# A change to a kernel

A Trainium2 kernel in raw Bass. Each change is traced through the code before it is run; then its result is given, and at the end why.

## The inputs

From the reference program:

~~~python
kernel_name = 'mk_seq_postln_d1_jaxref_r8_f17f9a'
_drawn_inputs = setup_inputs
def setup_inputs(seed: int=0):
    np.random.seed(seed)
    _w = jnp.asarray
    def _L0_attn_setup():
        import jax, jax.numpy as jnp
        import numpy as np
        H, KV, HD, HID = (32, 8, 128, 512)
        THETA, FACTOR, HI_FF, LO_FF, ORIG_MAX = (500000.0, 8.0, 4.0, 1.0, 1024)
        def _llama3_inv_freq():
            inv = 1.0 / THETA ** (np.arange(0, HD, 2, dtype=np.float64) / HD)
            wavelen = 2.0 * np.pi / inv
            low_wl = ORIG_MAX / LO_FF
            high_wl = ORIG_MAX / HI_FF
            smooth = (ORIG_MAX / wavelen - LO_FF) / (HI_FF - LO_FF)
            scaled = np.where(wavelen > low_wl, inv / FACTOR, inv)
            mid = (wavelen <= low_wl) & (wavelen >= high_wl)
            scaled = np.where(mid, (1 - smooth) * inv / FACTOR + smooth * inv, scaled)
            return scaled.astype(np.float32)
        def _rope_cos_sin(T):
            inv = _llama3_inv_freq()
            pos = np.arange(T, dtype=np.float32)
            freqs = pos[:, None] * inv[None, :]
            emb = np.concatenate([freqs, freqs], axis=-1)
            return (jnp.asarray(np.cos(emb)), jnp.asarray(np.sin(emb)))
        def _rotate_half(x):
            x1, x2 = jnp.split(x, 2, axis=-1)
            return jnp.concatenate([-x2, x1], axis=-1)
        key = jax.random.key(seed)
        ks = jax.random.split(key, 5)
        s = 1.0 / np.sqrt(HID)
        return {'x': jax.random.normal(ks[0], (1, 256, HID), jnp.float32), 'wq': jax.random.normal(ks[1], (HID, H * HD), jnp.float32) * s, 'wk': jax.random.normal(ks[2], (HID, KV * HD), jnp.float32) * s, 'wv': jax.random.normal(ks[3], (HID, KV * HD), jnp.float32) * s, 'wo': jax.random.normal(ks[4], (H * HD, HID), jnp.float32) * s}
    _L0_attn_in = _L0_attn_setup()
    def _L0_ffn_setup():
        import jax, jax.numpy as jnp
        import numpy as np
        RMS_EPS = 1e-05
        key = jax.random.key(seed)
        k1, k2, k3, k4 = jax.random.split(key, 4)
        B, S, H, I = (1, 256, 512, 1792)
        x = jax.random.normal(k1, (B, S, H), dtype=jnp.float32)
        ln_w = jnp.ones((H,), dtype=jnp.float32)
        gate_w = jax.random.normal(k2, (I, H), dtype=jnp.float32) * 0.02
        up_w = jax.random.normal(k3, (I, H), dtype=jnp.float32) * 0.02
        down_w = jax.random.normal(k4, (H, I), dtype=jnp.float32) * 0.02
        return {'x': x, 'ln_w': ln_w, 'gate_w': gate_w, 'up_w': up_w, 'down_w': down_w}
    _L0_ffn_in = _L0_ffn_setup()
    _d = {'L0_attn_x': _L0_attn_in['x'], 'L0_attn_wq': _L0_attn_in['wq'], 'L0_attn_wk': _L0_attn_in['wk'], 'L0_attn_wv': _L0_attn_in['wv'], 'L0_attn_wo': _L0_attn_in['wo'], 'L0_ffn_ln_w': _L0_ffn_in['ln_w'], 'L0_ffn_gate_w': _L0_ffn_in['gate_w'], 'L0_ffn_up_w': _L0_ffn_in['up_w'], 'L0_ffn_down_w': _L0_ffn_in['down_w']}
    _x0 = _d['L0_attn_x']
    _d['L0_attn_x'] = jax.random.normal(jax.random.fold_in(jax.random.key(seed), 1), (1, 1024, 512), dtype=_x0.dtype)
    del _x0
    return _d
def setup_inputs(seed=0):
    import zlib
    import numpy as np
    out = dict(_drawn_inputs(seed))
    spreads = {'L0_ffn_ln_w': (1.0, 0.2)}
    factors = {}
    for name, (base, spread) in spreads.items():
        noise = np.random.default_rng([zlib.crc32(name.encode()), seed]).standard_normal(out[name].shape)
        drawn = base * np.exp(spread * noise) if base else spread * noise
        out[name] = jnp.asarray(drawn.astype(out[name].dtype))
    for name, factor in factors.items():
        out[name] = (out[name] * factor).astype(out[name].dtype)
    return out
~~~

## The kernel

This version passes the check below. Parts that the changes do not touch are left out, as marked.

~~~python
from contextlib import ExitStack
import concourse.bass as bass
from concourse import mybir
F32 = mybir.dt.float32
F32R = mybir.dt.float32r
BF16 = mybir.dt.bfloat16
ALU = mybir.AluOpType
ACT = mybir.ActivationFunctionType
AX = mybir.AxisListType
P = 128
HEADS, KV_HEADS, HD = 32, 8, 128
T, HID, INTER = 1024, 512, 1792
REP = HEADS // KV_HEADS
NT = T // P
NC = HID // P
HALF = T // 2
HT = NT // 2
GROUPS = KV_HEADS
PAIRS = INTER // (2 * P)
LN_EPS = 1e-5
RMS_EPS = 1e-5
SCALAR_TILES = NT - 1
EARLY_TILES = 2
WARM_UP = 9
MASKED = 3.0e38
QB = P // 4
PITCH = (4, 7)
# ... lines 28 to 34 stand in the diff
        "head": REP, "pt0": REP * 2, "pt1": REP * 3,
        "x": REP * 4 + 6,
        "copy": REP * 2 + 4,
        "split": REP * 2 + 2,
        "y": REP * NT,
        "rope": REP * 2 + 2,
        "rot0": REP + 1, "rot1": REP + 1,
        "product": REP * 4 + 4,
        "recip": REP * 2,
        "pv0": REP, "pv1": REP,
        "wq": REP, "wo": REP, "wkv": 2,
        "stats": 0,
    }
    def __init__(self):
        self.n = dict.fromkeys(self.PER, 0)
        self.marks = {}
        self.group = 0
    def __getitem__(self, kind):
        return self.n[kind] + self.PER[kind] * self.group
    def at(self, kind, local):
        return local + self.PER[kind] * self.group
    def mark(self, name, kind):
        self.marks[name] = (kind, self.n[kind])
    def marked(self, name):
        return self.at(*self.marks[name])
    def add(self, kind, count=1):
        self.n[kind] += count
    def enter(self, group):
        self.group = group
    def leave(self, iterations):
        self.group = 0
        for kind, per in self.PER.items():
            self.n[kind] += per * (iterations - 1)
        for name, (kind, local) in self.marks.items():
            self.marks[name] = (kind, local + self.PER[kind] * (iterations - 1))
def products(kind, half):
# ... lines 71 to 105 stand in the diff
    width = P * (i + 1)
    if width <= 512:
        return [(0, 0, width)]
    return [(0, 0, width // 2), (512, width // 2, width // 2)]
def layer_kernel(nc, x, x_t, wq, wk, wv, wo, ln_w, gate_t, up_t, down_t, cos_t, sin_t, out):
    x_v = x.rearrange("b (i p) d -> p (b i) d", p=P)
    out_v = out.rearrange("b (i p) d -> p (b i) d", p=P)
    wq_v = wq.rearrange("(c p) n -> p c n", p=P)
    wk_v = wk.rearrange("(c p) n -> p c n", p=P)
    wv_v = wv.rearrange("(c p) n -> p c n", p=P)
    ln_w_v = ln_w.rearrange("(c p) -> p c", p=P)
    x_t_v = x_t.rearrange("(c p) t -> p c t", p=P)
    gate_v = gate_t.rearrange("(c p) i -> p c i", p=P)
    up_v = up_t.rearrange("(c p) i -> p c i", p=P)
    down_v = down_t.rearrange("(n p) k -> p n k", p=P)
    with ExitStack() as ctx:
        def sb(name, shape, dt=F32):
# ... lines 123 to 126 left out
        xT_hi, xT_lo = sb("xT_hi", [NC, T], F32R), sb("xT_lo", [NC, T], F32R)
# ... lines 128 to 136 left out
        wq_raw, wq_hi, wq_lo = sb("wq_raw", [NC, HD]), sb("wq_hi", [NC, HD], F32R), sb("wq_lo", [NC, HD], F32R)
        wkvo_raw = sb("wkvo_raw", [NC, HD])
        wkv_hi, wkv_lo = sb("wkv_hi", [NC, HD], F32R), sb("wkv_lo", [NC, HD], F32R)
        wo_hi, wo_lo = sb("wo_hi", [2, HID], F32R), sb("wo_lo", [2, HID], F32R)
# ... lines 141 to 145 left out
        ln_w_sb = sb("ln_w_sb", [NC])
# ... lines 147 to 152 left out
        def flat(tensor):
            dims = "abc"[:len(tensor.shape) - 1]
            return tensor[:] if len(dims) == 1 else tensor[:].rearrange(f"p {' '.join(dims)} -> p ({' '.join(dims)})")
        def part(tensor, at, shape):
            size = shape[0] * shape[1]
            return flat(tensor)[:, at:at + size].rearrange("p (a b) -> p a b", b=shape[1])
        gT = [part(t, 0, (NC, 2 * P)) for t in (Q_hi, Q_lo)]
        uT = [part(t, T, (NC, 2 * P)) for t in (K_hi, K_lo)]
        dT = [part(t, 0, (2, HID)) for t in (K_hi, K_lo)]
        act = [part(t[0], 0, (2, T)) for t in (PT_hi, PT_lo)]
        gate_raw, up_raw = part(turned[0], 0, (NC, 2 * P)), part(cos_sb, 0, (NC, 2 * P))
        nx = [flat(turned[1])[:, k * HID:(k + 1) * HID] for k in range(NT - 1)] + [sin_sb[:, 0:HID]]
        down_raw = part(probs, 0, (2, HID))
        xT_raw = part(y, 0, (NC, T))
# ... lines 167 to 169 left out
        xbank = [[S[:, c // 2, (c % 2) * HALF:(c % 2 + 1) * HALF] for c in range(NC)],
                 [ACC[:, c] for c in range(NC)]]
        def of_tiles(tensor, tiles, key=None):
            half, first, count = tiles[0] // HT, tiles[0] % HT, len(tiles)
            units = tensor[half][:].rearrange("p a (n i) -> p a n i", i=QB)
            if key is not None:
                at = first * PITCH[half] + key
                return units[:, :, at:at + (count - 1) * PITCH[half] + 1:PITCH[half], :]
            rows, at = tiles[-1] + 1, first * PITCH[half]
            if count == 1:
                return units[:, :, at:at + rows, :].rearrange("p a r i -> p a (r i)")
            whole = units[:, :, at:at + count * PITCH[half], :].rearrange("p a (u r) i -> p a u (r i)", u=count)
# ... lines 182 to 188 left out
        wq_in, wkv_in, wo_in = sem("wq_in"), sem("wkv_in"), sem("wo_in")
# ... lines 190 to 206 left out
        split_done = sem("split_done")
# ... lines 208 to 214 left out
        rope_lo_done = sem("rope_lo_done")
# ... lines 216 to 235 left out
        def _(sp):
            sp.dma_start(wq_raw[:], wq_v[:, :, 0:HD]).then_inc(wq_in, 16)
            for arrived, (half, begin, end) in zip(x_t_in, X_PARTS):
                if (half, begin) == (1, 0):
                    sp.dma_start(wkvo_raw[:], wk_v[:, :, 0:HD]).then_inc(wkv_in, 16)
# ... lines 241 to 245 left out
            sp.dma_start(wkvo_raw[:], wv_v[:, :, 0:HD]).then_inc(wkv_in, 16)
            def load_wq(h):
                sp.wait_ge(wq_done, h)
                sp.dma_start(wq_raw[:], wq_v[:, :, bass.ds(h * HD, HD)]).then_inc(wq_in, 16)
            def load_wo(h, before, count):
                sp.wait_ge(before, count)
                wo_rows = wo[bass.ds(h * HD, HD), :].rearrange("p (c n) -> p c n", c=NC)
                sp.dma_start(wkvo_raw[:], wo_rows).then_inc(wo_in, 16)
            n = Tally()
            def rotate():
                r, h = n.n["rope"] % 2, HD // 2
# ... lines 257 to 260 left out
                n.add("rope")
            def turn_over(k):
                half, tiles = SENT[k][0] // HT, SENT[k]
                cols = slice(tiles[0] % HT * PITCH[half] * QB, (tiles[-1] % HT * PITCH[half] + tiles[-1] + 1) * QB)
# ... lines 265 to 267 left out
            def step(j, i, last=False):
                n.add("tile")
                for k, tiles in enumerate(SENT):
                    if tiles[-1] == i:
                        sp.wait_ge(turn_done, n["tile"])
                        turn_over(k)
                for kind, half, _ in finished(j, i, last):
                    n.add("x")
                    if kind in "qk":
                        rotate()
                    n.add("copy", kind == "v")
            for u, (kind, _) in enumerate(START):
                n.add("x")
                if kind in "qk":
                    rotate()
                n.add("copy", kind == "v")
                if u == 0:
                    load_wq(1)
            load_wq(2)
            sp.wait_ge(xt_lo_done, 2 * NC)
            sp.dma_start(y[:], x_v).then_inc(x_in, 16)
            for j, i in FIRST_HEAD:
                if i == 5:
                    load_wo(0, wkv_done, 2)
                step(j, i)
                if i == 1:
                    with nc.allow_non_contiguous_dma(reason="512 words, once"):
                        sp.dma_start(ln_w_sb[:], ln_w_v).then_inc(ln_w_in, 16)
            with sp.Fori(0, GROUPS - 1) as g:
                n.enter(g)
                for j, i in LOOP_STEPS:
                    if i == 1 and j in (1, 3):
                        sp.wait_ge(wo_done, g * REP + j)
                        w_v = wk_v if j == 1 else wv_v
                        sp.dma_start(wkvo_raw[:], w_v[:, :, bass.ds(g * HD + HD, HD)]).then_inc(wkv_in, 16)
                    if i == 0:
                        load_wq(g * REP + (j + 2))
                    if i == 5:
                        load_wo(g * REP + j, *((wkv_done, g * 2 + (3 + j // 2)) if j % 2 else (wo_done, g * REP + j)))
                    step(j, i)
            n.leave(GROUPS - 1)
            for j, i in LAST_STEPS:
                if i == 0 and j + 2 < REP:
                    load_wq((GROUPS - 1) * REP + j + 2)
                if i == 5:
                    load_wo((GROUPS - 1) * REP + j, wo_done, (GROUPS - 1) * REP + j)
                step(j, i, last=True)
                if (j, i) == (REP - 1, 5):
                    sp.wait_ge(pt_in[0], HEADS * 64)
                    sp.wait_ge(pt_in[1], HEADS * 64)
                    sp.dma_start(gate_raw, gate_v[:, :, 0:2 * P]).then_inc(gate_in, 16)
                    sp.wait_ge(rope_sum_done, n["rope"])
# ... lines 320 to 327 left out
            sp.wait_ge(turn_done, HEADS * NT)
# ... lines 329 to 341 left out
        def _(pool):
# ... lines 343 to 353 left out
            def split(kind, raw, hi, lo, arrived, done, both=False):
                if both:
                    pool.wait_ge(arrived, n[kind] * 16 + 16)
                    nc.gpsimd.tensor_tensor(hi, raw, zero[:, 0:1].to_broadcast([P, NC * HD]), ALU.add).then_inc(w_hi_done, 1)
                pool.wait_ge(w_hi_done, n["wq"] + n["wo"] + n["wkv"] + 1)
                nc.gpsimd.tensor_tensor(lo, raw, hi.bitcast(F32), ALU.subtract).then_inc(done, 1)
                n.add(kind)
            def split_wq(both=False):
                split("wq", flat(wq_raw), flat(wq_hi), flat(wq_lo), wq_in, wq_done, both)
            def split_wkv(first=False, both=False):
                hi, lo = (wo_hi[:, 1], wo_lo[:, 1]) if first else (flat(wkv_hi), flat(wkv_lo))
                split("wkv", flat(wkvo_raw), hi, lo, wkv_in, wkv_done, both)
            def split_wo():
                slot = n.n["wo"] % 2
                split("wo", flat(wkvo_raw), wo_hi[:, slot], wo_lo[:, slot], wo_in, wo_done)
            def rope_sum(half, ago):
                r, cols = (n.n["rope"] - 1 - ago) % 2, slice(half * HALF, (half + 1) * HALF)
# ... lines 371 to 373 left out
                nc.gpsimd.tensor_tensor(rope_s[:, r], rope_s[:, r], sin_sb[:, cols], ALU.mult).then_inc(product_done, 1)
                n.add("product", 2)
                pool.wait_ge(product_done, n["product"])
                nc.gpsimd.tensor_tensor(qk_raw[:, r], qk_raw[:, r], rope_s[:, r], ALU.add).then_inc(rope_sum_done, 1)
            def rope_low(hi, lo, ago=0):
                r = (n.n["rope"] - 1 - ago) % 2
                pool.wait_ge(rope_hi_done, n["rope"] - ago)
                nc.gpsimd.tensor_tensor(lo, qk_raw[:, r], hi.bitcast(F32), ALU.subtract).then_inc(rope_lo_done, 1)
            def k_half(a, slot, half):
                return a[:, bass.ds(slot, 1), half * HALF:(half + 1) * HALF].rearrange("p a b -> p (a b)")
            def qk_halves(kind, half, head, k_slot):
                if kind == "q":
                    return [a[:, half * HALF:(half + 1) * HALF] for a in (Q_hi, Q_lo)]
                return [k_half(a, k_slot, half) for a in (K_hi, K_lo)]
            def pt_low(k):
                pool.wait_ge(pt_hi_done[0], n["pt0"] + 1)
                lo, hi = of_tiles(PT_lo, SENT[k]), of_tiles(PT_hi, SENT[k])
# ... lines 391 to 396 stand in the diff
                    split_wkv()
                for _, half, _, later, _ in ropes_due("sum", j, i, last):
                    rope_sum(half, later)
                for kind, half, head, later, _ in ropes_due("low", j, i, last):
# ... lines 401 to 408 stand in the diff
            pool.wait_ge(wq_done, 1)
            n.add("wq")
            split_wkv(both=True)
            split_wkv(first=True, both=True)
            pool.wait_ge(x_done, 3)
            split_wq(both=True)
            pool.wait_ge(cos_in, 16)
            pool.wait_ge(sin_in, 16)
            pool.wait_ge(rope_lo_done, 4)
            n.add("copy", len(START))
            n.add("rope", 4)
            n.add("rot0", 2)
            n.add("rot1", 2)
            for j, i in FIRST_HEAD:
                step(j, i, 0)
            with pool.Fori(0, GROUPS - 1) as g:
                n.enter(g)
                k_slot = pool.snap((g + 1) % 2)
                for j, i in LOOP_STEPS:
                    step(j, i, k_slot)
            n.leave(GROUPS - 1)
            for j, i in LAST_STEPS:
# ... lines 431 to 454 left out
        def _(act_e):
# ... lines 456 to 469 left out
            def pt_high(k, head):
                act_e.wait_ge(pt_in[k], head * 64 + 64)
                nc.scalar.activation(of_tiles(PT_hi, SENT[k]), of_tiles(PT_lo, SENT[k]).bitcast(F32),
                                     ACT.Copy).then_inc(pt_hi_done[SENT[k][0] // HT], 1)
            def weight_hi(kind, hi, raw, arrived):
                act_e.wait_ge(arrived, n[kind] * 16 + 16)
                nc.scalar.activation(hi, raw, ACT.Copy).then_inc(w_hi_done, 1)
                n.add(kind)
            def rope_high(hi, ago=0, summed=qk_raw):
                act_e.wait_ge(rope_sum_done, n["rope"] - ago)
                nc.scalar.activation(hi, summed[:, (n.n["rope"] - 1 - ago) % 2], ACT.Copy).then_inc(rope_hi_done, 1)
            def copy_out(kind, half, start=False):
                act_e.wait_ge(x_done, n["x"] + 1)
                dst, src = qk_raw[:, n.n["rope"] % 2], ACC[:, n.n["x"] % 2 * 2]
                if kind == "v":
                    dst = V_stage[:, half * HALF:(half + 1) * HALF].rearrange("p (k i b) -> p k b i", k=HT, b=4)
                    src = src.rearrange("p (k b i) -> p k b i", k=HT, b=4)
                if kind in "qk" and n.n["rope"] >= 2:
                    act_e.wait_ge(rope_sum_done if start else rope_lo_done, n["rope"] - 1)
                nc.scalar.activation(dst, src, ACT.Copy,
                                     scale=-1.0 if kind == "q" else 1.0).then_inc(copy_done, 1)
                n.add("rope", kind in "qk")
                n.add("x")
            def split_high(kind, half):
                act_e.wait_ge(x_done, n["x"] + 1)
                bank = n.n["x"] % 2 * 2
                if kind == "pv":
                    dst, src = by_query(O_hi, half), by_block(bank)
                else:
                    dst, src = V_hi[:, half * HT:(half + 1) * HT, :].rearrange("p a b -> p (a b)"), ACC[:, bank]
                nc.scalar.activation(dst, src, ACT.Copy).then_inc(split_hi_done, 1)
                n.add("x")
# ... lines 502 to 520 stand in the diff
                    cols = slice(half * HALF, (half + 1) * HALF)
                    hi = Q_hi[:, cols] if kind == "q" else \
                        K_hi[:, bass.ds(k_slot, 1), cols].rearrange("p a b -> p (a b)")
                    rope_high(hi, later)
            def xT_high(half, count, banks, scale=False):
                for c in range(NC):
                    act_e.wait_ge(xt_done, count + c + 1)
                    nc.scalar.activation(xT_hi[:, c, half * HALF:(half + 1) * HALF], banks[c], ACT.Copy,
                                         scale=ln_w_sb[:, c:c + 1] if scale else 1.0).then_inc(xt_hi_done, 1)
            act_e.wait_ge(wq_in, 16)
            nc.scalar.activation(wq_hi[:], wq_raw[:], ACT.Copy).then_inc(w_hi_done, 1)
            for arrived, (half, begin, end) in zip(x_t_in, X_PARTS):
                act_e.wait_ge(arrived, 16)
                for c in range(begin, end):
                    cols = slice(half * HALF, (half + 1) * HALF)
                    nc.scalar.activation(xT_hi[:, c, cols], xT_raw[:, c, cols], ACT.Copy).then_inc(xt_hi_done, 1)
            def start_high(u, ago):
                kind, half = START[u]
                cols = slice(half * HALF, (half + 1) * HALF)
                rope_high(Q_hi[:, cols] if kind == "q" else K_hi[:, 0, cols], ago, start_c)
            for u, (kind, half) in enumerate(START):
# ... lines 542 to 548 left out
            for j, i in FIRST_HEAD:
                step(j, i, 0)
            with act_e.Fori(0, GROUPS - 1) as g:
                n.enter(g)
                k_slot = act_e.snap((g + 1) % 2)
                for j, i in LOOP_STEPS:
                    step(j, i, k_slot)
            n.leave(GROUPS - 1)
            for j, i in LAST_STEPS:
# ... lines 558 to 583 left out
                act_e.wait_ge(prod_done, p * 4 + (u + 1))
                cols = slice(half * HALF, (half + 1) * HALF)
                nc.scalar.activation(act[0][:, i2, cols], rope_s[:, u % 2], ACT.Copy).then_inc(act_hi_done, 1)
            def pair(p, first=False, last=False):
                for u in range(4):
                    silu(p, u)
                    if first and u == 0:
                        xT_high(1, NC, xbank[1], scale=True)
                    act_high(p, u)
                    if u == 0:
                        if not first:
                            act_e.wait_ge(y_done, p * NT + y_base)
                        weight_high(p, 2)
                if not last:
                    weight_high(p + 1, 0)
                    weight_high(p + 1, 1)
# ... lines 600 to 607 stand in the diff
            weight_high(0, 0)
            weight_high(0, 1)
            act_e.wait_ge(ln_w_in, 16)
            xT_high(0, 0, xbank[0], scale=True)
            layer_deviation(1)
            rms_deviation(1)
            pair(0, first=True)
            with act_e.Fori(1, PAIRS - 1) as p:
                pair(p)
            pair(PAIRS - 1, last=True)
            def normalise(t):
                act_e.wait_ge(shift_done, t + 1)
                nc.scalar.activation(y[:, t, :], y[:, t, :], ACT.Identity, bias=shift[:, t:t + 1],
                                     scale=inv_spread[:, t:t + 1]).then_inc(out_ready, 1)
            for t in range(NT):
                act_e.wait_ge(var_done, NT + t + 1)
# ... lines 624 to 627 left out
        def _(dve):
# ... lines 629 to 655 left out
            def start_low(k):
# ... lines 657 to 660 left out
                nc.vector.tensor_tensor(lo, start_c[:, k % 2], hi.bitcast(F32), ALU.subtract).then_inc(rope_lo_done, 1)
            def start_rope(k, meanwhile=None):
# ... lines 663 to 665 left out
                if k >= 2:
                    dve.wait_ge(rope_lo_done, k - 1)
# ... lines 668 to 676 left out
            def split_low(kind, half, head):
                dve.wait_ge(split_hi_done, n["split"] + 1)
                bank = n.n["x"] % 2 * 2
                if kind == "pv":
# ... lines 681 to 684 left out
                nc.vector.tensor_tensor(lo, src, hi.bitcast(F32), ALU.subtract).then_inc(split_done, 1)
                n.add("x")
                n.add("split")
                if kind == "pv":
                    reciprocals(head, half)
            def reciprocals(head, half):
                rows = slice(half * HT, (half + 1) * HT)
                nc.vector.reciprocal(row_rcp[:, head % 2, rows], row_sum[:, head % 2, rows]).then_inc(rcp_done, 1)
                n.add("recip")
            def add_rows(t, head):
                dve.wait_ge(y_done, n["y"] + 1)
                dve.wait_ge(rcp_done, n["recip"])
                nc.vector.scalar_tensor_tensor(out=y[:, t, :], in0=ACC[:, 1 + n.n["y"] % 2 * 2],
                                               scalar=row_rcp[:, head % 2, t:t + 1], in1=y[:, t, :],
                                               op0=ALU.mult, op1=ALU.add).then_inc(y_free, 1)
                n.add("y")
            def splits(j, i, last=False):
                for kind, half, head in finished(j, i, last) if j >= 0 else ():
                    if kind in ("pv", "vt"):
                        split_low(kind, half, head)
                    else:
                        n.add("x")
            def step(j, i, last=False):
                tile = n.n["tile"] - 1
# ... lines 709 to 719 stand in the diff
            for half in range(2):
                for c in range(NC):
                    dve.wait_ge(xt_hi_done, half * NC + c + 1)
                    cols = slice(half * HALF, (half + 1) * HALF)
                    nc.vector.tensor_tensor(xT_lo[:, c, cols], xT_raw[:, c, cols], xT_hi[:, c, cols].bitcast(F32),
                                            ALU.subtract).then_inc(xt_lo_done, 1)
            dve.wait_ge(const_done, 8)
            dve.wait_ge(cos_in, 16)
            dve.wait_ge(sin_in, 16)
            for k in range(3):
                start_rope(k)
            start_rope(3, meanwhile=lambda: maximum(0))
            start_low(3)
            dve.wait_ge(copy_done, len(START))
            nc.vector.memset(eps_rms[:], RMS_EPS).then_inc(y_free, ADDS_BEFORE)
            n.add("x", len(START))
            for j, i in FIRST_HEAD:
                step(j, i)
            dve.wait_ge(x_in, 16)
            with dve.Fori(0, GROUPS - 1) as g:
                n.enter(g)
                for j, i in LOOP_STEPS:
                    step(j, i)
            n.leave(GROUPS - 1)
            for j, i in LAST_STEPS:
# ... lines 745 to 769 left out
                for t in ts:
                    aggregate(t)
            def inverses(turn, cols):
                dve.wait_ge(std_done, turn)
                nc.vector.reciprocal(inv_spread[:, cols], spread[:, cols]).then_inc(inv_done, 1)
                dve.wait_ge(inv_done, turn)
            def layer_norm(t):
                return nc.vector.tensor_scalar(y[:, t, :], y[:, t, :], mean_var[:, t, 0:1], inv_spread[:, t:t + 1],
                                               ALU.subtract, ALU.mult)
            def rms_norm(t):
                nc.vector.tensor_scalar(nx[t], y[:, t, :], inv_spread[:, t:t + 1], None, ALU.mult).then_inc(nx_done, 1)
            def xT_low(half):
                for c in range(NC):
                    dve.wait_ge(xt_hi_done, (2 + half) * NC + c + 1)
                    cols = slice(half * HALF, (half + 1) * HALF)
                    nc.vector.scalar_tensor_tensor(out=xT_lo[:, c, cols], in0=xbank[half][c], scalar=ln_w_sb[:, c:c + 1],
                                                   in1=xT_hi[:, c, cols].bitcast(F32), op0=ALU.mult,
# ... lines 787 to 792 stand in the diff
                add_rows(t, REP - 1)
            variances(tiles[0], n["y"])
            for k in (2, 3, 4):
                pt_low(k)
            inverses(1, cols[0])
            for t in tiles[0]:
                if t == 2:
                    split_low("pv", 1, REP - 1)
                layer_norm(t).then_inc(ln_done, 1)
            for t in (4, 5):
                add_rows(t, REP - 1)
            inverses(2, cols[0])
            for t in tiles[0]:
                rms_norm(t)
            for t in (6, 7):
                add_rows(t, REP - 1)
            y_base = n["y"]
            xT_low(0)
            variances(tiles[1], y_base)
            inverses(3, cols[1])
            for t in tiles[1]:
                layer_norm(t).then_inc(ln_done, 1)
            inverses(4, cols[1])
            for t in tiles[1]:
# ... lines 817 to 845 left out
                if t > 0:
                    aggregate(t - 1)
                statistics(t, y_base + (PAIRS - 1) * NT + t + 1)
                if t >= EARLY_TILES:
                    for done in early if t == EARLY_TILES else [t - 1]:
                        inverse(done)
            aggregate(NT - 1)
            finish(NT - 2)
            inverse(NT - 1)
            finish(NT - 1)
        @block.tensor
        def _(pe):
            n = Tally()
            def product(dst, a, b, start, stop):
                nc.tensor.matmul(dst, a[0], b[0], start=start, stop=False)
                nc.tensor.matmul(dst, a[0], b[1], start=False, stop=False)
                return nc.tensor.matmul(dst, a[1], b[0], start=False, stop=stop)
            def scores(j, i, k_slot):
                slot = n.n["tile"] % 2
                if i % HT == 0:
                    pe.wait_ge(rope_lo_done, n.marked(("q", i // HT)))
                if n.n["tile"] >= 2:
                    pe.wait_ge(exp_done, n["tile"] - 1)
                q = [a[:, i * P:(i + 1) * P] for a in (Q_hi, Q_lo)]
                for col, key, width in score_chunks(i):
                    dst = S[:, slot, col:col + width]
                    k = [a[:, bass.ds(k_slot, 1), key:key + width].rearrange("p a b -> p (a b)") for a in (K_hi, K_lo)]
                    nc.tensor.matmul(dst, q[0], k[0], start=True, stop=False)
                    nc.tensor.matmul(dst, q[0], k[1], start=False, stop=False)
                    last = nc.tensor.matmul(dst, q[1], k[0], start=False, stop=True)
                last.then_inc(score_done, 1)
                n.add("tile")
            def other(kind, half, head, begin, end, start=False):
                bank = n.n["x"] % 2 * 2
                acc, count = ACC[:, bank], products(kind, half)
                if begin == 0 and ("bank", bank) in n.marks:
                    pe.wait_ge(copy_done if n.marks["bank", bank][0] == "copy" else split_done, n.marked(("bank", bank)))
                if begin == 0 and kind in "qkv":
                    if kind == "q":
                        pe.wait_ge(wq_done, n["wq"] + 1)
                    else:
                        pe.wait_ge(wkv_done, n["wkv"] + 1)
                for k in range(begin, end):
                    if start and kind == "q":
                        pe.wait_ge(xt_lo_done, half * NC + k + 1)
                    if kind in "qkv":
                        w = (wq_hi, wq_lo) if kind == "q" else (wkv_hi, wkv_lo)
                        if start and kind == "v":
                            w = [a[:, 1].rearrange("p (c n) -> p c n", n=HD) for a in (wo_hi, wo_lo)]
                        cols = slice(half * HALF, (half + 1) * HALF)
                        last = product(acc, [a[:, k, :] for a in w], [a[:, k, cols] for a in (xT_hi, xT_lo)],
                                       k == 0, k == count - 1)
                    if kind == "vt":
                        key = (half * HT + k) * P
                        last = nc.tensor.transpose(acc[:, k * P:(k + 1) * P], V_stage[:, key:key + P], ident[:])
                    if kind == "pv":
                        first = max(0, k - HT * half)
                        if k == 0:
                            pe.wait_ge(pt_lo_done[half], (n[f"pv{half}"] + 1) * (2 + half))
                        pts = [of_tiles(pt, range(half * HT + first, half * HT + HT), k) for pt in (PT_hi, PT_lo)]
                        last = product(acc.rearrange("p (a u i) -> p a u i", a=4, i=QB)[:, :, first:, :],
                                       [v[:, k, :] for v in (V_hi, V_lo)], pts, k == 0, k == count - 1)
                if end < count:
                    return
                last.then_inc(x_done, 1)
                n.add("x")
                released = "copy" if kind in "qkv" else "split"
                n.add(released)
                n.mark(("bank", bank), released)
                if kind == "pv":
                    n.mark((kind, half), released)
                    n.add(f"pv{half}")
                if kind in "qk":
                    n.add("rope")
                    n.mark((kind, half), "rope")
                if half == 1 and kind in "qkv":
                    n.add("wq" if kind == "q" else "wkv")
            def rows(t):
                if t % HT == 0:
                    pe.wait_ge(split_done, n.marked(("pv", t // HT)))
                pe.wait_ge(wo_done, n["wo"] + 1)
                pe.wait_ge(y_free, n["y"] + (ADDS_BEFORE - 1))
                cols, slot = slice(t * P, (t + 1) * P), n.n["wo"] % 2
                o, w = (O_hi[:, cols], O_lo[:, cols]), (wo_hi[:, slot], wo_lo[:, slot])
                product(ACC[:, 1 + n.n["y"] % 2 * 2], o, w, True, True).then_inc(y_done, 1)
                n.add("y")
                n.add("wo", t == NT - 1)
            def step(j, i, slots, last=False):
                if not (last and (j, i) == LAST_STEPS[-1]):
                    following = j + (i + 1) // NT
# ... lines 936 to 942 stand in the diff
                    pe.wait_ge(nx_done, t + 1)
                    for c in range(NC):
                        last = nc.tensor.transpose(xbank[half][c][:, t % HT * P:(t % HT + 1) * P],
                                                   nx[t][:, c * P:(c + 1) * P], ident[:])
                        if t % HT == HT - 1:
                            last.then_inc(xt_done, 1)
            pe.wait_ge(const_done, 5)
            for _ in range(WARM_UP):
                nc.tensor.matmul(ACC[:, 1, 0:P], ident[:], ident[:], start=True, stop=True).then_inc(warm_done, 1)
            pe.wait_ge(warm_done, WARM_UP)
            for u, (kind, half) in enumerate(START):
                other(kind, half, 0, 0, NC, start=True)
                if kind == "k":
                    n.mark(("q", half), "rope")
            scores(0, 0, 0)
            for j, i in FIRST_HEAD:
                step(j, i, (0, 0))
            with pe.Fori(0, GROUPS - 1) as g:
                n.enter(g)
                slots = (pe.snap(g % 2), pe.snap((g + 1) % 2))
                for j, i in LOOP_STEPS:
                    step(j, i, slots)
            n.leave(GROUPS - 1)
            for j, i in LAST_STEPS:
                step(j, i, ((GROUPS - 1) % 2, 0), last=True)
            def gate_up(p, u, first=False):
                half, i2 = divmod(u, 2)
                if u >= 2 or not first:
                    pe.wait_ge(prod_done, p * 4 + (u - 1))
                cols, rows = slice(half * HALF, (half + 1) * HALF), slice(i2 * P, (i2 + 1) * P)
                for bank, w in enumerate((gT, uT)):
                    if u == 0:
                        pe.wait_ge(fw_lo_done, p * 3 + (1 + bank))
                    for c in range(NC):
                        if first and (u, bank, c) == (1, 1, NC // 2):
                            pe.wait_ge(y_free, y_base + ADDS_BEFORE)
                            transpose_rows(1)
                        if first and u % 2 == 0 and bank == 0:
                            pe.wait_ge(xt_lo_done, (2 + half) * NC + c + 1)
                        last = product(S[:, u % 2, bank * HALF:(bank + 1) * HALF], [a[:, c, rows] for a in w],
                                       [a[:, c, cols] for a in (xT_hi, xT_lo)], c == 0, c == NC - 1)
                last.then_inc(gu_done, 1)
            def down(p, t):
                if t % HT == 0:
                    pe.wait_ge(act_lo_done, p * 4 + (2 + t // HT * 2))
                pe.wait_ge(y_free, p * NT + (y_base + t + (ADDS_BEFORE - HT + 1)))
                cols = slice(t * P, (t + 1) * P)
                for i2 in range(2):
                    last = product(ACC[:, t % HT], [a[:, i2, cols] for a in act], [a[:, i2, :] for a in dT],
                                   i2 == 0, i2 == 1)
                last.then_inc(y_done, 1)
            def pair(p):
                for u in range(4):
                    gate_up(p, u)
                downs(p)
            def downs(p, tiles=range(NT)):
                if 0 in tiles:
# ... lines 1000 to 1006 stand in the diff
                rows(t)
            y_base = n["y"]
            transpose_rows(0)
            gate_up(0, 0, first=True)
            gate_up(0, 1, first=True)
            gate_up(0, 2, first=True)
            gate_up(0, 3, first=True)
            downs(0)
            with pe.Fori(1, PAIRS - 1) as p:
                pair(p)
            for u in range(3):
                gate_up(PAIRS - 1, u)
            downs(PAIRS - 1, range(EARLY_TILES))
            gate_up(PAIRS - 1, 3)
            downs(PAIRS - 1, range(EARLY_TILES, NT))
def rope_tables():
# ... lines 1023 to 1054 left out
        args.append(nc.dram_tensor(name, a.shape, mybir.dt.from_np(a.dtype), kind="ExternalInput").ap())
# ... lines 1056 to 1059 left out
~~~

## The check

Each version is built for the chip and then run in the instruction-level simulator with its race detector on. The run must end, and the outputs must be finite and agree with the reference within bounds. A version can fail by a data race, a semaphore race, a deadlock, NaN or inf, wrong values, a read of memory that it has not written, or a refusal by the build. The simulator fills memory that was never written with NaN and refuses most reads of bytes that still belong to an earlier tile.

## Change 1, to the kernel above

~~~diff
--- before.py
+++ after.py
@@ -28,7 +28,7 @@
 UNITS = (16, 29)
 SENT = ((0, 1), (2, 3), (4, 5), (6,), (7,))
 ADDS_BEFORE = 2
-KV_AT = {(2, 2): ("k", 0), (3, 2): ("k", 1), (3, 6): ("v", 0), (4, 2): ("v", 1)}
+KV_AT = {(1, 6): ("k", 0), (2, 6): ("k", 1), (3, 6): ("v", 0), (4, 6): ("v", 1)}
 class Tally:
     PER = {
         "tile": REP * NT,
@@ -71,35 +71,44 @@
     return {"pv": HT * (half + 1), "vt": HT}.get(kind, NC)
 def extras(j, i, last=False):
     heads = REP if last else 2 * REP
-    if i == 0 and j + 1 < heads:
-        return [("q", 0, j + 1, 0, NC)]
-    if i == 5:
-        return [("q", 1, j + 1, 0, NC)] * (j + 1 < heads) + [("vt", h, j, 0, HT) for h in range(2)] * (j % REP == 0)
+    units = []
+    if i in (0, 2) and j + 1 < heads:
+        units += [("q", i // 2, j + 1, 0, NC)]
+    if i == 4 and j > 0:
+        units += [("pv", 1, j - 1, 0, HT)]
+    if i == 5 and j > 0:
+        units += [("pv", 1, j - 1, HT, NT)]
+    if i == 7:
+        units += [("pv", 0, j, 0, HT)]
     if (j, i) in KV_AT and not last:
-        return [KV_AT[j, i] + (REP, 0, NC)]
-    if i == 3 and j > 0:
-        return [("pv", 1, j - 1, 0, HT)]
-    if i == 4:
-        return [("pv", 1, j - 1, HT, NT)] * (j > 0)
-    if i == 7:
-        return [("pv", 0, j, 0, HT)]
-    return []
+        units += [KV_AT[j, i] + (REP, 0, NC)]
+    if (j % REP, i) in ((0, 6), (1, 1)):
+        units += [("vt", j % REP, j, 0, HT)]
+    return units
 def row_tiles(j, i):
-    return {1: [0, 1], 2: [2, 3], 6: [4, 5], 7: [6, 7]}.get(i, []) if j > 0 else []
+    ago, tiles = ROWS_AT.get(i, (1, []))
+    return [(t, j - ago) for t in tiles if j >= ago]
 def finished(j, i, last=False):
     return [(kind, half, head) for kind, half, head, _, end in extras(j, i, last) if end == products(kind, half)]
-HIGH_AT = ((3, 0), (5, 0), (7, 0), (0, 1), (1, 1))
-LOW_AT = {0: (2,), 1: (3,), 2: (4,)}
-ROPE_STEPS = {"sum": 2, "high": 3, "low": 4}
+HIGH_AT = ((3, 0), (5, 0), (0, 1), (1, 1), (2, 1))
+LOW_AT = {1: (2,), 2: (3,), 3: (4,)}
+ROWS_AT = {0: (2, [6, 7]), 1: (1, [0, 1]), 3: (1, [2, 3]), 7: (1, [4, 5])}
+LATER = {("q", 0): (2, 3, 4), ("q", 1): (3, 5, 6), ("k", 0): (2, 3, 4), ("k", 1): (2, 3, 4)}
+STAGES = ("sum", "high", "low")
 def ropes_due(stage, j, i, last=False):
     def projected(ago):
         jj, ii = divmod(j * NT + i - ago, NT)
         return [unit for unit in (finished(jj, ii, last) if jj >= 0 else []) if unit[0] in "qk"]
-    before = sum(len(projected(later)) for later in range(1, ROPE_STEPS[stage]))
-    return [unit + (before, before + len(projected(0))) for unit in projected(ROPE_STEPS[stage])]
-FIRST_HEAD = [(0, i) for i in range(NT)]
-LOOP_STEPS = [(j, i) for j in range(1, REP + 1) for i in range(NT)]
-LAST_STEPS = [(j, i) for j in range(1, REP) for i in range(NT)]
+    due = []
+    for ago in range(NT, 0, -1):
+        before = sum(len(projected(later)) for later in range(1, ago))
+        due += [unit + (before, before + len(projected(0))) for unit in projected(ago)
+                if LATER[unit[:2]][STAGES.index(stage)] == ago]
+    return due
+ALL_STEPS = [(j, i) for j in range(REP + 2) for i in range(NT)]
+FIRST_HEAD = ALL_STEPS[:NT + 1]
+LOOP_STEPS = ALL_STEPS[NT + 1:(REP + 1) * NT + 1]
+LAST_STEPS = ALL_STEPS[NT + 1:REP * NT]
 X_PARTS = [(0, 0, 1), (0, 1, 2), (0, 2, NC), (1, 0, 2), (1, 2, NC)]
 START = [("q", 0), ("k", 0), ("q", 1), ("k", 1), ("v", 0), ("v", 1)]
 def score_chunks(i):
@@ -391,6 +400,8 @@
                 nc.gpsimd.tensor_tensor(lo, lo.bitcast(F32), hi.bitcast(F32), ALU.subtract).then_inc(pt_lo_done[0], 1)
                 n.add("pt0")
             def step(j, i, k_slot, last=False):
+                if i == 7:
+                    split_wo()
                 if i in (4, 5):
                     pt_low(i - 4)
                 if i == 4 and not last and j in (1, 3):
@@ -401,8 +412,6 @@
                     rope_low(*qk_halves(kind, half, head, k_slot), later)
                 if i == 6 and not (last and j >= REP - 2):
                     split_wq()
-                if i == 7:
-                    split_wo()
                 for kind, half, head in finished(j, i, last):
                     n.add("rope", kind in "qk")
                     n.add("copy", kind in "qkv")
@@ -502,19 +511,19 @@
             def step(j, i, k_slot, last=False):
                 if not (last and (j, i) == LAST_STEPS[-1]):
                     exponent(j + (i + 1) // NT, (i + 1) % NT)
+                if i == 7:
+                    weight_hi("wo", wo_hi[:, n.n["wo"] % 2], flat(wkvo_raw), wo_in)
+                for k, (step_of, ago) in enumerate(HIGH_AT):
+                    if i == step_of and j >= ago:
+                        pt_high(k, n["head"] - ago)
                 for kind, half, head in finished(j, i, last):
                     if kind in "qkv":
                         copy_out(kind, half)
                     else:
                         split_high(kind, half)
-                for k, (step_of, ago) in enumerate(HIGH_AT):
-                    if i == step_of and j >= ago:
-                        pt_high(k, n["head"] - ago)
                 if i == 3 and not last and j in (1, 3):
                     weight_hi("wkv", flat(wkv_hi), flat(wkvo_raw), wkv_in)
-                if i == 7:
-                    weight_hi("wo", wo_hi[:, n.n["wo"] % 2], flat(wkvo_raw), wo_in)
-                if i == 5 and not (last and j >= REP - 2):
+                if i == 3 and not (last and j >= REP - 2):
                     weight_hi("wq", flat(wq_hi), flat(wq_raw), wq_in)
                 n.add("head", i == NT - 1)
                 for kind, half, head, _, later in ropes_due("high", j, i, last):
@@ -600,8 +609,8 @@
             y_base = HEADS * NT
             act_e.wait_ge(eps_done, 1)
             nc.scalar.activation(table_scratch[:], eps_ln[:], ACT.Sqrt)
-            pt_high(3, HEADS - 1)
-            pt_high(4, HEADS - 1)
+            for k in (2, 3, 4):
+                pt_high(k, HEADS - 1)
             layer_deviation(0)
             split_high("pv", 1)
             rms_deviation(0)
@@ -709,11 +718,11 @@
                 if not (last and (j, i) == LAST_STEPS[-1]):
                     maximum((i + 1) % NT)
                 turn(i, tile)
+                splits(*((j, i - 1) if i else (j - 1, NT - 1)), last)
                 for k in LOW_AT.get(i, ()) if j > 0 else ():
                     pt_low(k)
-                splits(*((j, i - 1) if i else (j - 1, NT - 1)), last)
-                for t in row_tiles(j, i):
-                    add_rows(t, j - 1)
+                for t, head in row_tiles(j, i):
+                    add_rows(t, head)
             nc.vector.memset(eps_ln[:], LN_EPS).then_inc(eps_done, 1)
             dve.wait_ge(w_hi_done, 1)
             nc.vector.tensor_tensor(wq_lo[:], wq_raw[:], wq_hi[:].bitcast(F32), ALU.subtract).then_inc(wq_done, 1)
@@ -787,6 +796,8 @@
                                                    op1=ALU.subtract).then_inc(xt_lo_done, 1)
             tiles = [range(HT), range(HT, NT)]
             cols = [slice(0, HT), slice(HT, NT)]
+            for t in (6, 7):
+                add_rows(t, REP - 2)
             splits(*LAST_STEPS[-1], last=True)
             dve.wait_ge(ln_w_in, 16)
             for t in tiles[0]:
@@ -936,7 +947,7 @@
                     scores(following, (i + 1) % NT, slots[following // REP])
                 for part in extras(j, i, last):
                     other(*part)
-                for t in row_tiles(j, i):
+                for t, _ in row_tiles(j, i):
                     rows(t)
             def transpose_rows(half):
                 for t in range(half * HT, (half + 1) * HT):
@@ -1000,7 +1011,7 @@
                     pe.wait_ge(fw_lo_done, p * 3 + 3)
                 for t in tiles:
                     down(p, t)
-            for t in range(HT):
+            for t in (6, 7, 0, 1, 2, 3):
                 rows(t)
             other("pv", 1, REP - 1, 0, NT)
             for t in range(HT, NT):
~~~

### Trace

1. The hunks, in order.
- `KV_AT` moves to (1,6), (2,6), (3,6), (4,6).
- `extras` now gives q0 at i=0, q1 at i=2, pv1 at 4 and 5, pv0 at 7, then KV, then `vt` 0 at j%4==0, i=6 and `vt` 1 at j%4==1, i=1. This touches the ACC banks, V_stage and V_hi/V_lo.
- `ROWS_AT`, `HIGH_AT`, `LOW_AT` and `LATER` move the row products, P splits and rope stages.
- `FIRST_HEAD`, `LOOP_STEPS` and `LAST_STEPS` shift by one step.
- Pool: `split_wo` goes earlier within step 7.
- ACT: `weight_hi` for wo and `pt_high` go before the copies, and `weight_hi` for wq goes from i=5 to i=3.
- ACT tail: `pt_high` for k 2, 3, 4.
- DVE: `splits` goes before `pt_low`, and rows carry a head. The DVE and PE tails do rows 6, 7 of the previous head first.

2. Step lists. FIRST_HEAD = (0,0)..(0,7),(1,0). LOOP_STEPS = ALL_STEPS[9:41] = (1,1)..(5,0), 32 steps. LAST_STEPS = (1,1)..(3,7). Step (5,1) is the next trip's (1,1), so `vt` 1 occurs once per group. The V projection at (3,6) feeds `vt` 0 at (4,6), the one at (4,6) feeds `vt` 1 at (5,1), and pv1 of the old group ends at (4,5), before V half 0 is replaced. V's life across groups is consistent.

3. wkv. ACT writes wkv_hi at (1,3) and (3,3). The k units run at (1,6) and (2,6). ACT's `copy_out` at (2,6) waits on `x_done` for k1, so the (3,3) overwrite follows the read. Closed by `act_e.wait_ge(x_done, n["x"] + 1)`.

4. wq_hi is now written at i=3. Its last reader is q1 at i=2, and ACT's `copy_out` at i=2 waits on that unit's `x_done` first. Pool's wq_lo at i=6 waits on `w_hi_done`, which carries the same order. On both engines the order is wkv, wq, wo, so the counts agree. Closed.

5. Does pv0 wait for the transposed V? PE bank numbers: the six START units use x=0..5. Then (0,0) q0 x=6 bank 0; (0,2) q1 x=7 bank 2; (0,6) vt0 x=8 bank 0; (0,7) pv0 x=9 bank 2. The wait in `other` concerns only the same bank: `pe.wait_ge(copy_done if n.marks["bank", bank][0] == "copy" else split_done, ...)`. For pv0 that is q1's `copy_done`, not vt0's `split_done`. Before the change the order was q0, q1, vt0, vt1, pv0: pv0 had x=10, bank 0, and waited on vt0's split.

6. Can another wait cover it? Three candidates stand before pv0.
- `pe.wait_ge(pt_lo_done[half], (n[f"pv{half}"] + 1) * (2 + half))` asks for 2. Pool supplies these at steps 4 and 5, after ACT's `pt_high` at (3,0) and (5,0). ACT's vt0 split stands in its step 6, later in its stream.
- scores(1,0) at PE step (0,7) has n["tile"]=8 and waits `exp_done` >= 7, the exponent of tile 6, which ACT issues in step 5.
- scores(1,0) also waits `rope_lo_done` for q0, whose low stage is at pool step (0,4).

DVE writes V_lo in `splits` of (0,6), run in its step (0,7) after `maximum(0)`. That maximum concerns scores(1,0), issued by PE just before pv0. Nothing makes PE wait for V_hi on ACT or V_lo on DVE. The engines have their own streams and meet only by semaphores, as the Trainium skill's architecture page states, so these reads and writes are unordered.

7. The middle trip. At (4,5) pv1 takes bank b, (4,6) v1 bank b', vt0 bank b, (4,7) pv0 bank b'. pv0 waits for v1's `copy_done`. ACT handles v1's copy before vt0's `split_high`, so this does not cover it either. The hole recurs in every trip, with the old group's V in the buffer. In the first head no printed write to V_hi or V_lo precedes the read, so an early read could also find unwritten bytes.

8. vt1 and pv1. pv0 x=9, (1,0) q0 x=10, (1,1) vt1 x=11 bank 2, (1,2) q1 x=12, (1,4) pv1 x=13 bank 2. pv1 waits for vt1's `split_done`, and that count includes vt0. Half 1 is covered.

9. Loads of wq on SP, a stream the diff leaves alone while it shifts the lists. SP issues heads 0, 1 and 2 before FIRST_HEAD. The FIRST_HEAD loop has no `load_wq`. In the loop, `if i == 0: load_wq(g * REP + (j + 2))` formerly met (1,0) first, giving h=3. Now the first i==0 is (2,0), giving h=4. The trip ends with (5,0), h=7, and the next begins with 8. Only h=3 is never loaded.

10. Consequence. `wq_in` reaches 48. ACT splits head 2 at (0,3) and at (1,3) needs head 3's arrival, 64. SP at (2,0) waits `wq_done` >= 4, while the three arrived weights give 3. ACT and SP wait for each other: a certain hang if the run gets that far. It lies after (0,7), where the accesses of step 6 have already occurred.

11. Row products. At i=0 rows 6, 7 belong to head j-2. PE reads O by tile, and `rows` at t=4 waits for the mark of pv1, finished at i=5. The next pv1 comes a head later, after rows 6, 7 at i=0. The first such rows appear at (2,0), j=2. In the tail, `for t in (6, 7, 0, 1, 2, 3)` matches DVE's two `add_rows(t, REP - 2)` followed by tiles[0]. These counts agree.

12. Weighing. Two faults stand. The first met is at (0,7): PE reads V half 0 for pv0 while ACT and DVE write V_hi and V_lo, ordered by nothing. The missing load of head 3 then stops the run at (1,3)/(2,0). The hang is certain on every schedule. The unordered pair is also there on every schedule, because no semaphore chain joins the two sides, and it is met earlier. The race detector is expected to report V first, with the hang as the main alternative.

Verdict before the run: it fails with a data race (chance of passing: 2 in 100).

### Result

The version deadlocked.

~~~text
DeadlockException: Deadlock detected!
simulate(): machine quiescent with 14 timeline(s) still parked — deadlock:
  Core 0: PL waits for ACT, ACT waits for DVE, DVE waits for PE, PE waits for PL.
  The program has branches, so an instruction said to be still to come may never run.
  Core 0: PL is stuck at I-594 (TensorTensor, kernel.py:400): pt_hi_done0 (Sem134) is 0 and must be >= 1. ACT I-1067 (Activation, kernel.py:481) would add 1, but comes 2 instructions after I-1064, where ACT is stuck; 15 more instructions would add to it.
  Core 0: ACT is stuck at I-1064 (EventSe
~~~

## Trying a fix

Pool lacks the first `pt_hi_done0` increment, for `pt_low(0)` at (0,4). ACT stands two instructions before it; the cut message names the chain DVE, PE, Pool. `extras` now projects the next head's q1 at i=2, so `other` remarks `("q", 1)` with rope 6. PE's `scores(0, 4)` at (0,3) reads that mark instead of START's 4. Rope 6 is lowered by Pool at (1,0), behind (0,4). A repair keeps both heads' marks; keying by head parity keeps q1 at i=2. Same schedule slips, also mended: `pv` needs a wait for `vt` (step 6), SP never loads head 3 (step 9), and `turn_over` of tiles 4, 5 at i=5 meets `pv` half 1, which now ends at i=5; SP's left-out waits likely count only earlier units.

~~~diff
--- before.py
+++ after.py
@@ -280,4 +280,6 @@
                     if tiles[-1] == i:
                         sp.wait_ge(turn_done, n["tile"])
+                        if i == 5 and j > 0:
+                            sp.wait_ge(x_done, n["x"] + 1)
                         turn_over(k)
                 for kind, half, _ in finished(j, i, last):
@@ -299,4 +301,6 @@
                 if i == 5:
                     load_wo(0, wkv_done, 2)
+                if (j, i) == (1, 0):
+                    load_wq(3)
                 step(j, i)
                 if i == 1:
@@ -875,5 +879,5 @@
                 slot = n.n["tile"] % 2
                 if i % HT == 0:
-                    pe.wait_ge(rope_lo_done, n.marked(("q", i // HT)))
+                    pe.wait_ge(rope_lo_done, n.marked(("q", i // HT, j % 2)))
                 if n.n["tile"] >= 2:
                     pe.wait_ge(exp_done, n["tile"] - 1)
@@ -914,4 +918,5 @@
                         if k == 0:
                             pe.wait_ge(pt_lo_done[half], (n[f"pv{half}"] + 1) * (2 + half))
+                            pe.wait_ge(split_done, n.marked(("vt", half)))
                         pts = [of_tiles(pt, range(half * HT + first, half * HT + HT), k) for pt in (PT_hi, PT_lo)]
                         last = product(acc.rearrange("p (a u i) -> p a u i", a=4, i=QB)[:, :, first:, :],
@@ -924,10 +929,11 @@
                 n.add(released)
                 n.mark(("bank", bank), released)
+                if kind in ("pv", "vt"):
+                    n.mark((kind, half), released)
                 if kind == "pv":
-                    n.mark((kind, half), released)
                     n.add(f"pv{half}")
                 if kind in "qk":
                     n.add("rope")
-                    n.mark((kind, half), "rope")
+                    n.mark((kind, half, head % 2), "rope")
                 if half == 1 and kind in "qkv":
                     n.add("wq" if kind == "q" else "wkv")
@@ -965,5 +971,5 @@
                 other(kind, half, 0, 0, NC, start=True)
                 if kind == "k":
-                    n.mark(("q", half), "rope")
+                    n.mark(("q", half, 0), "rope")
             scores(0, 0, 0)
             for j, i in FIRST_HEAD:
~~~

`scores(0, 4)` now waits for 4 ropes, and the parity keys repeat with four heads per group. `vt` marks gain a wait that DVE meets after `maximum(0)`, whose scores PE issues first. Head 3's load makes 32 loads in all. SP's new wait needs only PE's unit at (j,5), which needs no later transfer of that head. The risk is a reuse of a buffer in left-out lines that counted on the old order; a pass is somewhat more likely than not. Chance of passing: 60 in 100.

The patched version passed the check.

The run confirms that the closed cycle at the mark is gone; the patched version was not run on a chip. The parity key cures it and keeps q1 at i=2. No run tested `load_wq(3)` or the `vt` wait alone. SP's `x_done` wait guesses at left-out lines and is not shown to be needed.

## Why change 1 failed

`marked` returns the count of the latest `mark` under its key, whatever head it was set for, so a producer that marks again ahead of the wait on the earlier mark makes that wait ask for the later increment. Such a wait asks for too much, and it hangs where the later increment itself depends on what follows the wait. Before change 1, q1 at i=5 came after `scores` of tile 4 in step 3 had read it. By the code, the waits form a closed cycle, so a chip would hang too.

The trace in hindsight. No step visited the half-head wait of `scores`. Step 6 took up only `scores(1,0)`, "also waits `rope_lo_done` for q0". Tile 4 of head 0 meets `if i % HT == 0` as well. Printing the value of the mark after (0,2) beside Pool's position would have shown the cycle.

Step 12 therefore named the wrong first fault: the stop at (0,3) comes before pv0 at (0,7). The hang of step 10 is a different one. Step 10's clause that the accesses of step 6 "have already occurred", and step 12's that the unordered pair "is met earlier", are false for the same reason: PE never gets past (0,3). So is step 12's sentence that the missing load of head 3 "then stops the run".

Steps 5 to 7 find a pair with no printed order, and step 9 a missing load of head 3. The patched version mends both, but the failing run reached neither, and no run tested either fault by itself.

To carry over. When a producer is moved earlier in a software pipeline, recompute each mark at every wait that reads it: a key without the head may already name the next head's increment.
